# A change to a kernel

A Trainium2 kernel in raw Bass. Each change is traced through the code before it is run; then its result is given, and at the end why.

## The inputs

The reference program's inputs, by name, type and shape:

~~~text
x: float32 [16, 64, 128]
ctx_1024: float32 [16, 64, 128]
_lenS2: int32 [16]
mask_BxSxS2_ik0: int32 [16, 64, 64]
L0_xattn_wq: float32 [128, 128]
L0_xattn_bq: float32 [128]
L0_xattn_wk: float32 [128, 128]
L0_xattn_bk: float32 [128]
L0_xattn_wv: float32 [128, 128]
L0_xattn_bv: float32 [128]
L0_xattn_wo: float32 [128, 128]
L0_xattn_bo: float32 [128]
L0_ffn_router_w: float32 [4, 128, 4]
L0_ffn_router_b: float32 [4, 4]
L0_ffn_ln_g: float32 [4, 4, 128]
L0_ffn_ln_b: float32 [4, 4, 128]
L0_ffn_w1: float32 [4, 4, 128, 512]
L0_ffn_b1: float32 [4, 4, 512]
L0_ffn_w2: float32 [4, 4, 512, 128]
L0_ffn_b2: float32 [4, 4, 128]
L1_xattn_Wq: float32 [128, 128]
L1_xattn_bq: float32 [128]
L1_xattn_Wk: float32 [128, 128]
L1_xattn_bk: float32 [128]
L1_xattn_Wv: float32 [128, 128]
L1_xattn_bv: float32 [128]
L1_xattn_Wo: float32 [128, 128]
L1_xattn_bo: float32 [128]
L1_ffn_gate_w: float32 [128, 8]
L1_ffn_gate_b: float32 [8]
L1_ffn_w1: float32 [8, 128, 512]
L1_ffn_b1: float32 [8, 512]
L1_ffn_w2: float32 [8, 512, 128]
L1_ffn_b2: float32 [8, 128]
L2_xattn_wq: float32 [16, 8, 8]
L2_xattn_bq: float32 [16, 8]
L2_xattn_wk: float32 [16, 8, 8]
L2_xattn_bk: float32 [16, 8]
L2_xattn_wv: float32 [16, 8, 8]
L2_xattn_bv: float32 [16, 8]
L2_xattn_wo: float32 [128, 128]
L2_xattn_bo: float32 [128]
L2_ffn_Wr: float32 [128, 8]
L2_ffn_br: float32 [8]
L2_ffn_W1: float32 [8, 128, 512]
L2_ffn_b1: float32 [8, 512]
L2_ffn_W2: float32 [8, 512, 128]
L2_ffn_b2: float32 [8, 128]
L3_xattn_wq: float32 [128, 128]
L3_xattn_wk: float32 [128, 128]
L3_xattn_wv: float32 [128, 128]
L3_xattn_wo: float32 [128, 128]
L3_xattn_bo: float32 [128]
L3_ffn_Wq: float32 [128, 128]
L3_ffn_Wk: float32 [128, 128]
L3_ffn_Wv: float32 [128, 128]
L3_ffn_Wo: float32 [128, 128]
L3_ffn_g1: float32 [128]
L3_ffn_b1: float32 [128]
L3_ffn_g2: float32 [128]
L3_ffn_b2: float32 [128]
L3_ffn_Wg: float32 [128, 8]
L3_ffn_W1: float32 [8, 128, 64]
L3_ffn_W2: float32 [8, 64, 128]
~~~

## The kernel

This version passes the check below. Parts that the changes do not touch are left out, as marked.

~~~python
from contextlib import ExitStack
import concourse.bass as bass
from concourse import mybir
F32 = mybir.dt.float32
I32 = mybir.dt.int32
ALU = mybir.AluOpType
ACT = mybir.ActivationFunctionType
AX = mybir.AxisListType.X
P = 128
BATCH, SEQ = 16, 64
TILES = BATCH * SEQ // P
HEADS, HD = 16, 8
# ... lines 13 to 17 left out
NEG_CACHE = -1e30 / SCALE
CAPACITY = int(1.25 * BATCH * SEQ / 8)
LAYERS0, E0, E8 = 4, 4, 8
CACHE, SELF = 3, 4
# ... lines 22 to 28 stand in the diff
    with ExitStack() as ctx:
        def sb(name, shape, dt=F32):
            return ctx.enter_context(nc.sbuf_tensor(name, shape, dt))
        def sem(name):
            return ctx.enter_context(nc.semaphore(name))
# ... lines 34 to 43 left out
        ctxT = sb("ctxT", [P, TILES * P])
        keys_all = sb("keys_all", [P, 2, TILES * SEQ])
        cacheV = sb("cacheV", [SEQ, BATCH, P])
        nat = sb("nat", [P, 12, P])
        wat = sb("wat", [P, 20, P])
# ... lines 49 to 55 stand in the diff
        b2_l12 = sb("b2_l12", [E8, 2, P])
        w1c = sb("w1c", [P, E8, FF // E8])
        w2c = sb("w2c", [P, CH, P])
        esel = sb("esel", [E8, E8, FF // E8])
        ident = sb("ident", [P, P])
        ones = sb("ones", [P, P])
# ... lines 62 to 78 left out
        mask = sb("mask", [P, TILES, SEQ], I32)
        kill = [sb(f"kill{i}", [P, SEQ], I32) for i in range(2)]
        xn = [sb(f"xn{i}", [P, P]) for i in range(2)]
        stat = [sb(f"stat{i}", [P, 6]) for i in range(2)]
        mv = [sb(f"mv{i}", [P, 2]) for i in range(2)]
# ... lines 84 to 94 stand in the diff
        smax = sb("smax", [P, HEADS])
        rsum = sb("rsum", [P, HEADS])
        on = sb("on", [P, HEADS, HD])
        oT = sb("oT", [P, P])
# ... lines 99 to 110 left out
        seen = sb("seen", [P, TILES, E8])
        comb = sb("comb", [P, TILES, E8])
        combT = sb("combT", [E8, TILES * P])
        ps = ctx.enter_context(nc.psum_tensor("ps", [P, 8, 512], F32))
# ... lines 115 to 135 stand in the diff
        def kview(a, par):
            k = shape(a)[2]
            return kbd[par][:, 0:HEADS * k].rearrange("p (s j k) -> p s j k", s=2, k=k)
        def attention_tiles(a, eng, body):
# ... lines 140 to 150 left out
        def V(a, t):
            return TILES * a + t + 1
        def wait(eng, name, value):
            if not isinstance(value, int) or value > 0:
                eng.wait_ge(S[name], value)
        @block.sync
        def _(sp):
# ... lines 158 to 192 left out
            dst = out.rearrange("b s d -> (b s) d").rearrange("(t p) d -> p t d", p=P)
# ... lines 194 to 198 left out
        def _(pool):
            def ld(dst, src, s="in_bias"):
                pool.dma_start(dst, src).then_inc(S[s], 16)
# ... lines 202 to 211 left out
            pool.affine_select(out=m16[:], in_=m16[:], compare_op=ALU.is_ge, fill=0.0, base=0,
                               pattern=[[-HD, HEADS]], channel_multiplier=1).then_inc(S["c_id"], 1)
            pool.wait_ge(S["c_id"], 2)
            pool.affine_select(out=m16[:], in_=m16[:], compare_op=ALU.is_ge, fill=0.0, base=HD - 1,
                               pattern=[[HD, HEADS]], channel_multiplier=-1).then_inc(S["c_id"], 1)
            ld(bt_rows[0:64, 0, :], A["L0_ffn_b1"].rearrange("l e (c f) -> (l e c) f", f=P))
            ld(bt_rows[64:80, 0, :], A["L0_ffn_ln_g"].rearrange("l e h -> (l e) h"))
            ld(bt_rows[80:96, 0, :], A["L0_ffn_ln_b"].rearrange("l e h -> (l e) h"))
            ld(bt_rows[96:128, 0, :], A["L1_ffn_b1"].rearrange("e (c f) -> (e c) f", f=P))
            ld(bt_rows[0:32, 1, :], A["L2_ffn_b1"].rearrange("e (c f) -> (e c) f", f=P))
            for n, v in enumerate(("bq", "bk")):
                for a, w in enumerate((A[f"L0_xattn_{v}"], A[f"L1_xattn_{v}"], A[f"L2_xattn_{v}"].rearrange("h e -> (h e)"))):
# ... lines 224 to 239 stand in the diff
            ld(rw[:, 0:16].rearrange("p (l e) -> p l e", e=E0), A["L0_ffn_router_w"].rearrange("l h e -> h l e"))
            ld(rw[:, 16:24], A["L1_ffn_gate_w"])
            ld(rw[:, 24:32], A["L2_ffn_Wr"])
            ld(rw[:, 32:40], A["L3_ffn_Wg"])
# ... lines 244 to 246 left out
            pool.dma_start(cacheV[:], A["ctx_1024"].rearrange("b s d -> s b d")).then_inc(S["in_cv"], 16)
            pool.affine_select(out=tri[:], in_=ones[:], compare_op=ALU.is_ge, fill=0.0, base=0,
                               pattern=[[1, P]], channel_multiplier=-1).then_inc(S["c_pool"], 1)
            pool.affine_select(out=esel[:], in_=esel[:], compare_op=ALU.is_equal, fill=0.0, base=0,
                               pattern=[[-1, E8], [0, FF // E8]], channel_multiplier=1).then_inc(S["c_pool"], 1)
            pool.memset(epow[:, 0:TILES], -0.5).then_inc(S["c_pool"], 1)
            pool.memset(epow[:, TILES:2 * TILES], EPS).then_inc(S["c_pool"], 1)
            pool.memset(neg[:, 0:1], NEG_MASK).then_inc(S["c_pool"], 1)
            pool.memset(neg[:, 1:2], NEG_CACHE).then_inc(S["c_pool"], 1)
            pool.iota(order[:], pattern=[[-1, E8]], base=E8, channel_multiplier=0,
                      allow_small_or_imprecise_dtypes=True).then_inc(S["c_pool"], 1)
            pool.iota(iota_k[:], pattern=[[1, SEQ]], base=0, channel_multiplier=0,
                      allow_small_or_imprecise_dtypes=True).then_inc(S["c_pool"], 1)
# ... lines 260 to 273 stand in the diff
            def power(v, s, e, n, name, val):
                pool.wait_ge(S[name + "mv"], val)
                pool.tensor_tensor(e, v, epow[:, TILES:TILES + n], ALU.add).then_inc(S[name + "ve"], 1)
                pool.wait_ge(S[name + "ve"], val)
                pool.tensor_tensor(s, e, epow[:, 0:n], ALU.pow).then_inc(S[name + "rstd"], 1)
            def attention(a):
# ... lines 280 to 313 stand in the diff
            attention(0)
            norm(0)
            with pool.Fori(0, LAYERS0) as l:
                norm(l + 1)
# ... lines 318 to 321 left out
                for e in range(E0):
                    g = l * E0 + e
                    if e >= 2:
                        pool.wait_ge(S["e_h"], 8 * (g - 2) + 8)
# ... lines 326 to 334 left out
            for s in range(2):
                mult(keys_all[:, s], keys_all[:, s], past_k[:].rearrange("p t k -> p (t k)")).then_inc(S["c_cache"], 1)
            pool.wait_ge(S["in_cv"], 16)
            mult(cacheV[:], cacheV[:], past_v[0:SEQ, :, None].broadcast_to([SEQ, BATCH, P])).then_inc(S["c_cache"], 1)
            pool.wait_ge(S["c_cache"], 3)
# ... lines 340 to 343 left out
            pool.wait_ge(S["a_res"], TILES * 5)
            pool.tensor_tensor(x[:], x[:], cur[:], ALU.add).then_inc(S["l3_res"], 1)
        @block.scalar
        def _(act):
# ... lines 348 to 362 stand in the diff
                        wait(act, "a_s", V(a, f) - 2)
                        act.wait_ge(S["a_xT"], V(a, f))
                        turned = bankA[:, 0:P].rearrange("p (b k) -> p b k", b=2)
                        if a == SELF:
                            copy(xnT[par][:], turned[:, :, None, :].broadcast_to([P, 2, 2, SEQ])).then_inc(S["a_xT_sb"], 1)
                        else:
                            copy(xnT[par][:, :, 0, :], turned).then_inc(S["a_xT_sb"], 1)
                    if c is not None:
                        act.wait_ge(S["a_sub"], V(a, c))
                        pv = pview(a, par)
                        act.activation(pv, pv, ACT.Exp, scale=SCALE).then_inc(S["a_exp"], 1)
                    if f is not None:
                        if a >= CACHE:
                            wait(act, "a_kbd", V(a, f) - 2)
                        act.wait_ge(S["a_qk"], V(a, f))
                        q = bankA[:, 0:P].rearrange("p (s k) -> p s k", s=2)
                        for b in range(2):
                            r = slice(64 * b, 64 * b + 64)
                            if a < CACHE:
                                for s in range(2):
                                    last = act.activation(qT[par][r, s, r], q[r, s, :], ACT.Identity,
                                                          bias=bt[r, BQ + 2 * a + s:BQ + 2 * a + s + 1])
                            else:
                                copy(qT[par][r, :, r], q[r, :, :])
# ... lines 387 to 409 stand in the diff
                    act.wait_ge(S["n_T"], 2 * call + g + 1)
                    copy(dst[:, 512 * g:512 * g + 512], ps[:, 6 + g, :]).then_inc(S["n_T_sb"], 1)
            def gates(m, e):
                act.wait_ge(S["g_sub"], m + 1)
                act.activation(g_exp[:, :, 0:e], g_exp[:, :, 0:e], ACT.Exp).then_inc(S["g_ex"], 1)
            def gates_T(m, e):
                for g in range(2):
                    act.wait_ge(S["g_cT"], 2 * m + g + 1)
                    copy(combT[0:e, 512 * g:512 * g + 512], ps[0:e, 6 + g, :]).then_inc(S["g_cT_sb"], 1)
            def hidden(step, parity, col, func, first=False):
                if not first:
                    wait(act, "e_y", step - 1)
                for c in range(CH):
                    act.wait_ge(S["e_h"], 4 * step + c + 1)
                    act.activation(hs[parity][:, c, :], hid[c], func, bias=lay_b1[:, col + c:col + c + 1]).then_inc(S["e_h_sb"], 1)
            def biases(col, n, count, used=None):
                if used is not None:
                    act.wait_ge(S["e_h_sb"], used)
                    act.nop(nofuse=True)
# ... lines 429 to 434 stand in the diff
                biases(B1_L0 + 16 * l, 16, l + 1)
                gates(l, E0)
                for s in range(2 * E0):
                    hidden(8 * l + s, s % 2, s // 2 * CH, ACT.Gelu, first=(s < 2))
                    if s == 0:
# ... lines 440 to 445 stand in the diff
                biases(table, CH, laid, CH * base)
                hidden(base, 0, 0, ACT.Relu)
                gates_T(m, E8)
# ... lines 449 to 457 left out
            for s in range(2):
                for c in range(CH):
                    act.wait_ge(S["l3_h"], 4 * s + c + 1)
                    act.activation(hs[s][:, c, :], hid[c], ACT.Relu).then_inc(S["l3_h_sb"], 1)
                if s == 0:
                    gates_T(6, E8)
        @block.tensor
        def _(pe):
# ... lines 466 to 472 stand in the diff
                last = pe.transpose(ps[:, 5 + t // 4, (t % 4) * P:(t % 4 + 1) * P], ctx_tok[:, t, :], ident[:])
# ... lines 474 to 527 stand in the diff
                            ch = 4 * q + k
                            last = pe.transpose(ps[:, 4 + q % 2, k * P:(k + 1) * P], prob[par][:, ch * P:(ch + 1) * P], ident[:])
# ... lines 530 to 546 stand in the diff
                    pe.transpose(bankB[:, 256:384], on[:].rearrange("p h d -> p (h d)"), ident[:]).then_inc(S["a_oT"], 1)
                def out_y(p):
# ... lines 549 to 576 stand in the diff
                for g in range(2):
                    for k in range(4):
                        last = pe.transpose(ps[:, 6 + g, k * P:(k + 1) * P], src[:, 4 * g + k, :], ident[:])
# ... lines 580 to 603 left out
            def hidden(step, half, slot, loads, src, first=False):
                if half == 0:
                    pe.wait_ge(S["in_w1" + "ab"[slot]], loads)
                for c in range(CH):
                    if not first:
                        wait(pe, "e_h_sb", 4 * step + c - 3)
                    pe.matmul(hid[c], lhsT=w1s[slot][:, c * P:(c + 1) * P], rhs=src[:, 512 * half:512 * half + 512],
                              start=True, stop=True).then_inc(S["e_h"], 1)
            def outputs(step, half, slot, loads, first=False):
                pe.wait_ge(S["e_h_sb"], 4 * step + 4)
                if half == 0:
                    pe.wait_ge(S["in_w2" + "ab"[slot]], loads)
                if not first:
                    wait(pe, "e_acc", step - 1)
                for k in range(4):
                    for c in range(CH):
                        last = pe.matmul(ps[:, 4 + half, k * P:(k + 1) * P], lhsT=hs[half][:, c, k * P:(k + 1) * P],
# ... lines 621 to 626 stand in the diff
                turn_tokens(2 * l + 1, xh)
                router(curT, bass.ds(l * E0, E0), E0)
                for s in range(2 * E0 + 1):
                    if s < 2 * E0:
                        e = s // 2
                        if s % 2 == 0:
                            pe.wait_ge(S["e_xe"], E0 * l + e + 1)
                        hidden(8 * l + s, s % 2, e % 2, 16 * (2 * l + e // 2 + 1), xe[e % 2], first=(s == 0))
                    if s == 0:
                        gates_T(l, E0)
                        gated_bias(b2_l0[:, bass.ds(l, 1), :].rearrange("e o h -> e (o h)"), E0)
                    else:
                        outputs(8 * l + s - 1, (s - 1) % 2, (s - 1) // 2 % 2, 16 * (2 * l + (s - 1) // 4 + 1), first=(s < 3))
                pe.wait_ge(S["g_init"], l + 1)
# ... lines 641 to 646 stand in the diff
                hidden(base, 0, 0, 16 * (base // 4 + 1), xhT)
                if m == 4:
                    rank()
# ... lines 650 to 676 left out
            for s in range(2):
# ... lines 678 to 689 left out
                last.then_inc(S["l3_y"], 1)
        @block.vector
        def _(dve):
            def link(ins, name, value):
                ins.then_inc(S[name], 1)
                dve.wait_ge(S[name], value)
            dve.wait_ge(S["c_id"], 3)
            dve.tensor_reduce(m8[:], m16[:].rearrange("p (i j) -> p j i", j=HEADS // 2), AX, ALU.add).then_inc(S["c_dve"], 1)
            dve.wait_ge(S["in_wt"], 16 * 20)
            for n in range(3):
                dve.tensor_tensor(nat[:, 4 + n, :].rearrange("p (h d) -> p h d", d=HD),
# ... lines 701 to 707 stand in the diff
                r = slice(64 * b, 64 * b + 64)
                dve.tensor_copy(len_half[r, :], len_f[r, :].rearrange("p (t b) -> p b t", b=2)[:, b]).then_inc(S["c_past"], 1)
            dve.wait_ge(S["c_past"], 2)
            dve.tensor_tensor(past_k[:], iota_k[:, None, :].broadcast_to([P, TILES, SEQ]),
                              len_half[:, :, None].broadcast_to([P, TILES, SEQ]), ALU.is_lt).then_inc(S["c_past"], 1)
            dve.tensor_tensor(past_v[:], iota_p[:, 0:1].broadcast_to([P, BATCH]), len_f[:], ALU.is_lt).then_inc(S["c_past"], 1)
            dve.tensor_scalar(kill_cache[:], iota_k[:], len_max[:, 0:1], None, ALU.is_ge).then_inc(S["c_past"], 1)
            dve.wait_ge(S["in_x"], 16)
            dve.wait_ge(S["in_mask"], 16)
            def attention(a):
                src = cur if a == SELF else x
                def stats(t, par):
                    link(dve.bn_stats(stat[par][:], src[:, bass.ds(t, 1), :].rearrange("p o d -> p (o d)")), "a_stat", V(a, t))
                    dve.nop(nofuse=True)
                    dve.bn_aggr(mv[par][:], stat[par][:]).then_inc(S["a_mv"], 1)
                def normal(t, par):
                    dve.wait_ge(S["a_mv"], V(a, t))
                    dve.wait_ge(S["a_rstd"], V(a, t))
                    wait(dve, "a_xT", V(a, t) - 2)
                    o = dve.tensor_scalar(xn[par][:], src[:, bass.ds(t, 1), :].rearrange("p o d -> p (o d)"),
# ... lines 728 to 739 stand in the diff
                                               0, None, ALU.is_equal), "a_kill", c + 1)
                        dve.nop(nofuse=True)
                        link(dve.copy_predicated(s, kill[par][:, None, None, :].broadcast_to(full),
                                                 neg[:, 0:1, None, None].broadcast_to(full)), "a_masked", c + 1)
# ... lines 744 to 749 left out
                    if a > 0 or not isinstance(c, int) or c >= 1:
                        dve.wait_ge(S["a_pT"], GROUP_BASE[a] + (GROUPS[a] * (c - 1) + 1 if not isinstance(c, int) or c >= 1 else 0))
                    dve.tensor_tensor(pview(a, par), s, mx[:, :, :, None].broadcast_to([P, n, j, k]), ALU.subtract
                                      ).then_inc(S["a_sub"], 1)
                def out_norm(p):
                    dve.wait_ge(S["a_o"], V(a, p))
                    o = bankB[:, 0:HEADS * (HD + 1)].rearrange("p (h w) -> p h w", w=HD + 1)
# ... lines 757 to 780 stand in the diff
                        dve.wait_ge(S["a_bo"], V(a, p))
# ... lines 782 to 801 stand in the diff
                for t in range(TILES):
                    last = dve.bn_stats(stat8[:, t, :], src[:, t, :])
                link(last, "n_stat", k + 1)
                dve.nop(nofuse=True)
# ... lines 806 to 812 left out
            def gate(m, e, bias, ranked=False):
                full = [P, TILES, e]
# ... lines 815 to 882 left out
            link(dve.tensor_tensor(x[:], x[:], cur[:], ALU.add), "l0_x", 1)
            for a, m, base in ((1, 4, STEP_L1), (2, 5, STEP_L2)):
# ... lines 885 to 896 left out
                dve.wait_ge(S["e_acc"], base + 2 * E8)
            attention(CACHE)
            norm(7, x, cur).then_inc(S["n_done"], 1)
# ... lines 900 to 908 stand in the diff
            for s in range(2):
                for c in range(CH):
                    k = 4 * s + c
                    dve.wait_ge(S["l3_h_sb"], k + 1)
                    dve.wait_ge(S["l3_gate"], k + 1)
                    dve.tensor_tensor(hs[s][:, c, :], ps[:, 4 + k % 2, :], hs[s][:, c, :], ALU.mult).then_inc(S["l3_gated"], 1)
                dve.wait_ge(S["l3_res"], 1)
                dve.wait_ge(S["l3_y"], s + 1)
                dve.tensor_tensor(x[:, 4 * s:4 * s + 4, :], ps[:, 6 + s, :].rearrange("p (t d) -> p t d", d=P),
                                  x[:, 4 * s:4 * s + 4, :], ALU.add).then_inc(S["l3_x"], 1)
BIAS_LOADS = 5 + 12 + 1 + 3 + 4 + 4 + 3 + 4 + 3
GATE_LINKS = 17
def kernel(**inputs):
# ... lines 922 to 931 left out
    shape = tuple(inputs["x"].shape)
# ... lines 933 to 936 left out
~~~

## The check

Each version is built for the chip and then run in the instruction-level simulator with its race detector on. The run must end, and the outputs must be finite and agree with the reference within bounds. A version can fail by a data race, a semaphore race, a deadlock, NaN or inf, wrong values, a read of memory that it has not written, or a refusal by the build. The simulator fills memory that was never written with NaN and refuses most reads of bytes that still belong to an earlier tile.

## Change 1, to the kernel above

~~~diff
--- before.py
+++ after.py
@@ -22,7 +22,7 @@
 GROUPS = [2, 2, 2, 4, 2]
 GROUP_BASE = [TILES * sum(GROUPS[:a]) for a in range(5)]
 B1_L0, LNG_L0, LNB_L0, B1_L1 = 0, 64, 80, 96
-B1_L2, BQ, BK = 128, 160, 166
+B1_L2, BQ, BK, BV = 128, 160, 166, 172
 STEP_L1 = 2 * LAYERS0 * E0
 STEP_L2 = STEP_L1 + 2 * E8
 def build(nc, A, out):
@@ -49,7 +49,10 @@
         rows8 = sb("rows8", [P, 3, HD])
         bt_rows = sb("bt_rows", [P, 2, P])
         bt = sb("bt", [P, 256])
-        bcast = sb("bcast", [P, 11, P])
+        bcast = sb("bcast", [P, 4, P])
+        bo = sb("bo", [1, 4, P])
+        out_bias = sb("out_bias", [P, 4, P])
+        bv_wide = sb("bv_wide", [P, 3, P])
         rbias = sb("rbias", [P, 4 * E0 + 2 * E8])
         rw = sb("rw", [P, 4 * E0 + 3 * E8])
         b2_l0 = sb("b2_l0", [E0, LAYERS0, P])
@@ -84,11 +87,10 @@
         ve = [sb(f"ve{i}", [P, 1]) for i in range(2)]
         rstd = [sb(f"rstd{i}", [P, 1]) for i in range(2)]
         xnT = [sb(f"xnT{i}", [P, 2, 2, SEQ]) for i in range(2)]
-        kvT = [sb(f"kvT{i}", [P, 2, 2, SEQ]) for i in range(2)]
         qT = [sb(f"qT{i}", [P, 2, P]) for i in range(2)]
         kT = [sb(f"kT{i}", [P, 2, SEQ]) for i in range(2)]
         kbd = [sb(f"kbd{i}", [P, HEADS * P]) for i in range(2)]
-        vbd = [sb(f"vbd{i}", [P, 2, HEADS // 2, 2 * (HD + 1)]) for i in range(2)]
+        vbd = sb("vbd", [P, BATCH, HEADS // 2, 2 * (HD + 1)])
         vca = [sb(f"vca{i}", [P, 2, HEADS, HD + 1]) for i in range(2)]
         prob = [sb(f"prob{i}", [P, HEADS * P]) for i in range(2)]
         probT = sb("probT", [P, HEADS, P])
@@ -115,21 +117,21 @@
         hid = [ps[:, c, :] for c in range(4)]
         bankA, bankB = ps[:, 6, :], ps[:, 7, :]
         names = """in_x in_ctx in_wt in_bias in_w2nd in_mask in_w1a in_w1b in_w2a in_w2b
-            c_id0 c_id c_pool c_dve c_bd c_past c_cache c_wT c_w_sb c_bT c_b_sb c_cT c_c_sb
+            c_id0 c_id c_pool c_dve c_bd c_past c_cache c_wT c_w_sb c_bvw c_bT c_b_sb c_cT c_c_sb
             a_stat a_mv a_ve a_rstd a_xn a_xT a_xT_sb a_qk a_qk_sb a_kv a_kbd a_vpast a_v a_s a_kill a_masked a_max a_sub a_exp
             a_pT a_pT_sb a_o a_rs a_on a_oT a_oT_sb a_y a_res a_aff
             n_stat n_mv n_ve n_rstd n_aff n_done n_T n_T_sb g_logits g_ln g_sub g_ex g_comb g_rank g_cT g_cT_sb g_b2 g_init
-            k_ps k_sb a_bo e_xe e_h e_h_sb e_y e_acc l0_x l3_res l3_gate l3_gated l3_h l3_h_sb l3_y l3_x stored""".split()
+            k_ps k_sb v_ps v_sb ob_ps ob_sb a_vm a_bo e_xe e_h e_h_sb e_y e_acc l0_x l3_res l3_gate l3_gated l3_h l3_h_sb l3_y l3_x stored""".split()
         names += ["in_cv", 'g_csum', 'lay_pool', 'lay_act']
         S = {n: sem(n) for n in names}
         block = ctx.enter_context(nc.Block())
         def shape(a):
             return (4, 4, P) if a == CACHE else (2, 8, SEQ)
-        def sview(a):
+        def sview(a, par):
             n, j, k = shape(a)
-            return ps[:, 0:n, :].rearrange("p i (j k) -> p i j k", k=k)
-        def vps(a):
-            return bankA[:, 2 * P:4 * P] if a == CACHE else ps[:, 2, 0:2 * P]
+            b0 = 0 if a == CACHE else 2 * par
+            return ps[:, b0:b0 + n, :].rearrange("p i (j k) -> p i j k", k=k)
+        tile_values = bankA[:, 2 * P:4 * P]
         def pview(a, par):
             n, j, k = shape(a)
             return prob[par][:, 0:HEADS * k].rearrange("p (i j k) -> p i j k", i=n, k=k)
@@ -224,16 +226,15 @@
                     row0 = 32 + 6 * n + 2 * a
                     for half in range(2):
                         ld(bt_rows[row0:row0 + 2, 1, 64 * half:64 * half + 64], w.rearrange("(s d) -> s d", s=2))
+            for a, w in enumerate((A["L0_xattn_bv"], A["L1_xattn_bv"], A["L2_xattn_bv"].rearrange("h e -> (h e)"))):
+                ld(bt_rows[44 + a:45 + a, 1, :], w.rearrange("(a n) -> a n", a=1))
             def every(v):
                 return v.partition_broadcast(P)
             ld(len_i[:], every(A["_lenS2"]))
-            ld(bcast[:, 0, :], every(A["L0_xattn_bv"]))
-            ld(bcast[:, 1, :], every(A["L1_xattn_bv"]))
-            ld(bcast[:, 2, :], every(A["L2_xattn_bv"].rearrange("h e -> (h e)")))
             for n, v in enumerate(("g1", "b1", "g2", "b2")):
-                ld(bcast[:, 3 + n, :], every(A[f"L3_ffn_{v}"]))
+                ld(bcast[:, n, :], every(A[f"L3_ffn_{v}"]))
             for l in range(4):
-                ld(bcast[:, 7 + l, :], every(A[f"L{l}_xattn_bo"]))
+                ld(bo[:, l, :], A[f"L{l}_xattn_bo"].rearrange("(a n) -> a n", a=1))
             ld(rbias[:, 0:16], every(A["L0_ffn_router_b"].rearrange("l e -> (l e)")))
             ld(rbias[:, 16:24], every(A["L1_ffn_gate_b"]))
             ld(rbias[:, 24:32], every(A["L2_ffn_br"]))
@@ -260,14 +261,14 @@
             pool.iota(iota_p[:], pattern=[[0, 1]], base=0, channel_multiplier=1,
                       allow_small_or_imprecise_dtypes=True).then_inc(S["c_pool"], 1)
             for i in range(2):
-                pool.memset(vbd[i][:], 0.0).then_inc(S["c_pool"], 1)
                 pool.memset(vca[i][:], 1.0).then_inc(S["c_pool"], 1)
-            pool.wait_ge(S["c_pool"], 13)
-            for i in range(2):
-                pool.memset(vbd[i][0:SEQ, :, :, HD:HD + 1], 1.0).then_inc(S["c_pool"], 1)
-                pool.memset(vbd[i][SEQ:P, :, :, 2 * HD + 1:2 * HD + 2], 1.0).then_inc(S["c_pool"], 1)
-            pool.wait_ge(S["c_pool"], 17)
-            pool.wait_ge(S["c_c_sb"], 2)
+            pool.memset(vbd[:], 0.0).then_inc(S["c_pool"], 1)
+            pool.wait_ge(S["c_pool"], 12)
+            pool.memset(vbd[0:SEQ, :, :, HD:HD + 1], 1.0).then_inc(S["c_pool"], 1)
+            pool.memset(vbd[SEQ:P, :, :, 2 * HD + 1:2 * HD + 2], 1.0).then_inc(S["c_pool"], 1)
+            pool.wait_ge(S["c_pool"], 14)
+            pool.wait_ge(S["c_b_sb"], 1)
+            pool.tensor_copy(bv_wide[:], bt[:, BV:BV + 3, None].broadcast_to([P, 3, P])).then_inc(S["c_bvw"], 1)
             pool.wait_ge(S["c_dve"], 1)
             def mult(o, a, b):
                 return pool.tensor_tensor(o, a, b, ALU.mult)
@@ -280,34 +281,34 @@
                 def body(f, s, c, p, nn, par):
                     if f is not None:
                         wait(pool, "a_s", V(a, f) - 2)
-                        if a < CACHE:
-                            tile = ctxT[:, bass.ds(f * P, P)].rearrange("p (b k) -> p b k", b=2)
-                            pool.tensor_copy(kvT[par][:], tile[:, :, None, :].broadcast_to([P, 2, 2, SEQ])).then_inc(S["a_kv"], 1)
                         kv, full = kview(a, par), [P, 2, HEADS // 2, SEQ]
                         hm = m8[:, None, :, None].broadcast_to(full)
                         if a <= CACHE:
                             old = keys_all[:, :, bass.ds(f * SEQ, SEQ)]
                             last = mult(kv[:, :, :, 0:SEQ], old[:, :, None, :].broadcast_to(full), hm)
-                        if a >= CACHE:
-                            pool.wait_ge(S["a_qk_sb"], V(a, f))
-                            k0 = SEQ if a == CACHE else 0
-                            last = mult(kv[:, :, :, k0:k0 + SEQ], kT[par][:, :, None, :].broadcast_to(full), hm)
-                        last.then_inc(S["a_kbd"], 1)
+                        if a < CACHE:
+                            last.then_inc(S["a_kbd"], 1)
                         if a != SELF:
                             pool.wait_ge(S["a_xn"], V(a, f))
                             tile = x[:, bass.ds(f, 1), :]
-                            pool.tensor_tensor(tile, tile, bcast[:, 7 + a:8 + a, :], ALU.add).then_inc(S["a_bo"], 1)
+                            pool.tensor_tensor(tile, tile, out_bias[:, a:a + 1, :], ALU.add).then_inc(S["a_bo"], 1)
+                    if nn is not None:
+                        o = 1 - par
+                        power(mv[o][:, 1:2], rstd[o][:], ve[o][:], 1, "a_", V(a, nn))
+                    if f is not None and a >= CACHE:
+                        pool.wait_ge(S["a_qk_sb"], V(a, f))
+                        k0 = SEQ if a == CACHE else 0
+                        mult(kv[:, :, :, k0:k0 + SEQ], kT[par][:, :, None, :].broadcast_to(full), hm).then_inc(S["a_kbd"], 1)
                     if c is not None and a == CACHE:
                         wait(pool, "a_o", V(a, c) - 2)
                         pool.nop(nofuse=True)
                         pool.tensor_copy(vca[par][0:SEQ, :, :, 0:HD],
                                          cacheV[:, bass.ds(c * 2, 2), :].rearrange("k b (h d) -> k b h d", d=HD)
                                          ).then_inc(S["a_vpast"], 1)
-                    if nn is not None:
-                        o = 1 - par
-                        power(mv[o][:, 1:2], rstd[o][:], ve[o][:], 1, "a_", V(a, nn))
                 if a < CACHE:
                     pool.wait_ge(S["k_sb"], 2 * (a + 1))
+                if a < SELF:
+                    pool.wait_ge(S["ob_sb"], a + 1)
                 attention_tiles(a, pool, body)
             def norm(k):
                 power(mv8[:, :, 1], rstd8[:], ve8[:], TILES, "n_", k + 1)
@@ -348,15 +349,37 @@
             def copy(o, i):
                 return act.activation(o, i, ACT.Copy)
             act.wait_ge(S["c_bT"], 1)
-            copy(bt[:], ps[:, 4, 0:256]).then_inc(S["c_b_sb"], 1)
+            copy(bt[:], bankB[:, 0:256]).then_inc(S["c_b_sb"], 1)
             act.wait_ge(S["c_b_sb"], 1)
             for g in range(2):
                 act.wait_ge(S["c_cT"], g + 1)
                 copy(ctxT[:, 512 * g:512 * g + 512], ps[:, 5 + g, :]).then_inc(S["c_c_sb"], 1)
-            for g in range(3):
+            def weights(g):
                 act.wait_ge(S["c_wT"], g + 1)
-                dst = wat[:, [0, 8, 12][g]:[0, 8, 12][g] + 4, :]
-                copy(dst, ps[:, g, :].rearrange("p (m n) -> p m n", n=P)).then_inc(S["c_w_sb"], 1)
+                slot = [0, 8, 12][g]
+                copy(wat[:, slot:slot + 4, :], (bankB if g else ps[:, 0, :]).rearrange("p (m n) -> p m n", n=P)
+                     ).then_inc(S["c_w_sb"], 1)
+            def context(a):
+                act.wait_ge(S["k_ps"], a + 1)
+                for s in range(2):
+                    if a == CACHE:
+                        copy(keys_all[:, s], ps[:, 4 + s, :]).then_inc(S["k_sb"], 1)
+                    else:
+                        act.activation(keys_all[:, s], ps[:, 4 + s, :], ACT.Identity,
+                                       bias=bt[:, BK + 2 * a + s:BK + 2 * a + s + 1]).then_inc(S["k_sb"], 1)
+                if a < CACHE:
+                    for g in range(4):
+                        act.wait_ge(S["v_ps"], 4 * a + g + 1)
+                        for half in range(2):
+                            r = slice(64 * half, 64 * half + 64)
+                            v = ps[r, g, :].rearrange("p (b c g d) -> p b c g d", b=4, g=2, d=HD)[:, :, :, half, :]
+                            last = copy(vbd[r, 4 * g:4 * g + 4, :, (HD + 1) * half:(HD + 1) * half + HD], v)
+                        last.then_inc(S["v_sb"], 1)
+                act.wait_ge(S["ob_ps"], a + 1)
+                copy(out_bias[:, a, :], bankA[:, 0:P]).then_inc(S["ob_sb"], 1)
+            weights(0)
+            act.wait_ge(S["c_pool"], 14)
+            context(0)
             def attention(a):
                 def body(f, s, c, p, nn, par):
                     if f is not None:
@@ -387,23 +410,19 @@
                         if a >= CACHE:
                             last = copy(kT[par][:], bankA[:, P:2 * P].rearrange("p (s k) -> p s k", s=2))
                         last.then_inc(S["a_qk_sb"], 1)
+                    def turned_probs(q):
+                        act.wait_ge(S["a_pT"], GROUP_BASE[a] + GROUPS[a] * c + q + 1)
+                        copy(probT[:, 4 * q:4 * q + 4, :], ps[:, 4 + q % 2, :].rearrange("p (c n) -> p c n", n=P)
+                             ).then_inc(S["a_pT_sb"], 1)
+                    if c is not None:
+                        wait(act, "a_o", V(a, c) - 1)
+                        turned_probs(0)
                     if p is not None:
                         act.wait_ge(S["a_oT"], V(a, p))
                         copy(oT[:], bankB[:, 256:384]).then_inc(S["a_oT_sb"], 1)
                     if c is not None:
-                        wait(act, "a_o", V(a, c) - 1)
-                        for q in range(GROUPS[a]):
-                            act.wait_ge(S["a_pT"], GROUP_BASE[a] + GROUPS[a] * c + q + 1)
-                            copy(probT[:, 4 * q:4 * q + 4, :], ps[:, 4 + q % 2, :].rearrange("p (c n) -> p c n", n=P)
-                                 ).then_inc(S["a_pT_sb"], 1)
-                if a <= CACHE:
-                    act.wait_ge(S["k_ps"], a + 1)
-                    for s in range(2):
-                        if a == CACHE:
-                            copy(keys_all[:, s], ps[:, s, :]).then_inc(S["k_sb"], 1)
-                        else:
-                            act.activation(keys_all[:, s], ps[:, s, :], ACT.Identity,
-                                           bias=bt[:, BK + 2 * a + s:BK + 2 * a + s + 1]).then_inc(S["k_sb"], 1)
+                        for q in range(1, GROUPS[a]):
+                            turned_probs(q)
                 attention_tiles(a, act, body)
             def transposed(call, dst):
                 for g in range(2):
@@ -429,6 +448,8 @@
                 act.activation(lay_b1[:, 0:n], bt[:, bass.ds(col, n)], ACT.Copy).then_inc(S["lay_act"], 1)
                 act.wait_ge(S["lay_act"], count)
             attention(0)
+            context(1)
+            weights(1)
             with act.Fori(0, LAYERS0) as l:
                 transposed(2 * l, curT)
                 transposed(2 * l + 1, xhT)
@@ -440,6 +461,9 @@
                         gates_T(l, E0)
             for a, m, base, table in ((1, 4, STEP_L1, B1_L1), (2, 5, STEP_L2, B1_L2)):
                 attention(a)
+                context(a + 1)
+                if a == 1:
+                    weights(2)
                 transposed(m + 4, xhT)
                 gates(m, E8)
                 laid = LAYERS0 + E8 * (m - 4) + 1
@@ -466,7 +490,7 @@
             pe.wait_ge(S["c_id"], 3)
             pe.wait_ge(S["in_bias"], 16 * BIAS_LOADS)
             for n in range(2):
-                last = pe.transpose(ps[:, 4, n * P:(n + 1) * P], bt_rows[:, n, :], ident[:])
+                last = pe.transpose(bankB[:, n * P:(n + 1) * P], bt_rows[:, n, :], ident[:])
             last.then_inc(S["c_bT"], 1)
             pe.wait_ge(S["in_ctx"], 16)
             for t in range(TILES):
@@ -474,54 +498,83 @@
                 if t % 4 == 3:
                     last.then_inc(S["c_cT"], 1)
             pe.wait_ge(S["in_wt"], 16 * 20)
-            pe.wait_ge(S["c_bd"], 3)
-            for m in range(12):
-                last = pe.transpose(ps[:, m // 4, (m % 4) * P:(m % 4 + 1) * P], nat[:, m, :], ident[:])
-                if m % 4 == 3:
-                    last.then_inc(S["c_wT"], 1)
-            pe.wait_ge(S["c_w_sb"], 3)
+            def weights(g):
+                if g == 1:
+                    pe.wait_ge(S["c_bd"], 3)
+                for m in range(4):
+                    last = pe.transpose((bankB if g else ps[:, 0, :])[:, m * P:(m + 1) * P], nat[:, 4 * g + m, :], ident[:])
+                last.then_inc(S["c_wT"], 1)
+            def context(a):
+                wk, wv, wo = (wat[:, 4 * a + n, :] for n in (1, 2, 3))
+                seqs = ctxT[:].rearrange("p (t b k) -> p b t k", b=2, k=SEQ)
+                for s in range(2):
+                    for b in range(2):
+                        last = pe.matmul(ps[64 * b:64 * b + 64, 4 + s, :].rearrange("p (t k) -> p t k", k=SEQ),
+                                         lhsT=(ident if a == CACHE else wk)[:, 64 * s:64 * s + 64], rhs=seqs[:, b],
+                                         start=True, stop=True)
+                last.then_inc(S["k_ps"], 1)
+                if a < CACHE:
+                    for b in range(BATCH):
+                        for half in range(2):
+                            last = pe.matmul(ps[64 * half:64 * half + 64, b // 4, (b % 4) * P:(b % 4 + 1) * P],
+                                             lhsT=ctxT[:, SEQ * b:SEQ * b + SEQ], rhs=wv, start=True, stop=True)
+                        if b % 4 == 3:
+                            last.then_inc(S["v_ps"], 1)
+                    if a == 0:
+                        pe.wait_ge(S["c_bvw"], 1)
+                    pe.matmul(bankA[:, 0:P], lhsT=bv_wide[:, a, :], rhs=wo, start=True, stop=False)
+                pe.matmul(bankA[:, 0:P], lhsT=ones[0:1, :], rhs=bo[:, a, :], start=(a == CACHE), stop=True
+                          ).then_inc(S["ob_ps"], 1)
+            def context_read(a):
+                pe.wait_ge(S["k_sb"], 2 * a + 2)
+                if a < CACHE:
+                    pe.wait_ge(S["v_sb"], 4 * a + 4)
+                pe.wait_ge(S["ob_sb"], a + 1)
+            weights(0)
+            pe.wait_ge(S["c_w_sb"], 1)
             pe.wait_ge(S["c_c_sb"], 2)
             pe.wait_ge(S["c_b_sb"], 1)
+            context(0)
+            context_read(0)
             def attention(a):
                 wq, wk, wv, wo = (wat[:, 4 * a + n, :] for n in range(4))
                 def front_x(f, par):
                     pe.wait_ge(S["a_xn"], V(a, f))
                     wait(pe, "a_qk_sb", V(a, f) - 1)
-                    if a == CACHE:
-                        wait(pe, "a_v", V(a, f) - 2)
+                    if a >= CACHE:
+                        wait(pe, "a_v", TILES * (a - CACHE) + f - 1)
                     pe.transpose(bankA[:, 0:P], xn[par][:], ident[:]).then_inc(S["a_xT"], 1)
                 def front_qk(f, par):
-                    pe.wait_ge(S["a_xT_sb"], V(a, f))
                     for n, w in enumerate((wq, wk) if a >= CACHE else (wq,)):
                         for s in range(2):
                             for b in range(2):
                                 last = pe.matmul(bankA[64 * b:64 * b + 64, n * P + 64 * s:n * P + 64 * s + 64],
                                                  lhsT=w[:, 64 * s:64 * s + 64], rhs=xnT[par][:, b, 0, :], start=True, stop=True)
                     last.then_inc(S["a_qk"], 1)
-                def score(s, o, f):
+                def new_values(s, o):
+                    for b in range(2):
+                        dst = tile_values[:, b * P:(b + 1) * P]
+                        if a == CACHE:
+                            last = pe.matmul(dst[SEQ:P, :], lhsT=xnT[o][:, b, 0, :], rhs=wv, start=True, stop=True)
+                        else:
+                            last = pe.matmul(dst, lhsT=xnT[o][:, b, :, :].rearrange("p d k -> p (d k)"), rhs=wv,
+                                             start=True, stop=True)
+                    last.then_inc(S["a_vm"], 1)
+                def score(s, o):
                     pe.wait_ge(S["a_kbd"], V(a, s))
-                    wait(pe, "a_sub", V(a, s) - 1)
-                    wait(pe, "a_v", V(a, s) - 1)
-                    if a == CACHE and f is not None:
-                        pe.wait_ge(S["a_qk_sb"], V(a, f))
-                    if a < CACHE:
-                        pe.wait_ge(S["a_kv"], V(a, s))
-                    src = kvT[o] if a < CACHE else xnT[o]
-                    for b in range(2):
-                        if a == CACHE:
-                            pe.matmul(vps(a)[SEQ:P, b * P:(b + 1) * P], lhsT=src[:, b, 0, :], rhs=wv, start=True, stop=True)
-                        else:
-                            pe.matmul(vps(a)[:, b * P:(b + 1) * P], lhsT=src[:, b, :, :].rearrange("p d k -> p (d k)"),
-                                      rhs=wv, start=True, stop=True)
+                    pe.wait_ge(S["a_qk_sb"], V(a, s))
+                    if a == CACHE:
+                        wait(pe, "a_sub", V(a, s) - 1)
+                    else:
+                        wait(pe, "a_sub", V(a, s) - 2)
                     kv, (n, j, k) = kview(a, o), shape(a)
                     for i in range(n):
                         half, h0 = i * j // 8, i * j % 8
-                        last = pe.matmul(sview(a)[:, i, :, :], lhsT=qT[o][:, half, :], rhs=kv[:, half, h0:h0 + j, :],
+                        last = pe.matmul(sview(a, o)[:, i, :, :], lhsT=qT[o][:, half, :], rhs=kv[:, half, h0:h0 + j, :],
                                          start=True, stop=True)
                     last.then_inc(S["a_s"], 1)
-                def turn(c, par):
-                    pe.wait_ge(S["a_exp"], V(a, c))
-                    for q in range(GROUPS[a]):
+                def turn(c, par, groups):
+                    for q in groups:
                         done = GROUP_BASE[a] + GROUPS[a] * c + q
                         wait(pe, "a_pT_sb", done - 1)
                         for k in range(4):
@@ -530,17 +583,21 @@
                         last.then_inc(S["a_pT"], 1)
                 def values(p, o):
                     pe.wait_ge(S["a_pT_sb"], GROUP_BASE[a] + GROUPS[a] * (p + 1))
-                    pe.wait_ge(S["a_v"], V(a, p))
+                    if a >= CACHE:
+                        pe.wait_ge(S["a_v"], TILES * (a - CACHE) + p + 1)
                     if a == CACHE:
                         pe.wait_ge(S["a_vpast"], p + 1)
                     wait(pe, "a_res", V(a, p) - 1)
                     chunks = 4 * GROUPS[a]
                     w = HEADS * (HD + 1) // chunks
-                    v = vca[o] if a == CACHE else vbd[o]
+                    def v(b, c):
+                        if a == CACHE:
+                            return vca[o][:, b, c, :]
+                        return vbd[:, bass.ds(2 * p + b, 1), c, :].rearrange("p o w -> p (o w)")
                     for c in range(chunks):
                         for b in range(2):
                             last = pe.matmul(bankB[64 * b:64 * b + 64, w * c:w * c + w], lhsT=probT[:, c, 64 * b:64 * b + 64],
-                                             rhs=v[:, b, c, :], start=True, stop=True)
+                                             rhs=v(b, c), start=True, stop=True)
                     last.then_inc(S["a_o"], 1)
                 def out_T(p):
                     pe.wait_ge(S["a_on"], V(a, p))
@@ -549,28 +606,27 @@
                     pe.wait_ge(S["a_oT_sb"], V(a, p))
                     pe.matmul(bankB[:, 384:512], lhsT=oT[:], rhs=wo, start=True, stop=True).then_inc(S["a_y"], 1)
                 def body(f, s, c, p, nn, par):
+                    if s is not None:
+                        score(s, 1 - par)
                     if f is not None:
                         front_x(f, par)
                     if p is not None:
                         values(p, 1 - par)
                     if f is not None:
+                        pe.wait_ge(S["a_xT_sb"], V(a, f))
+                    if s is not None and a >= CACHE:
+                        new_values(s, 1 - par)
+                    if f is not None:
                         front_qk(f, par)
+                    if c is not None:
+                        pe.wait_ge(S["a_exp"], V(a, c))
+                        turn(c, par, (0,))
                     if p is not None:
                         out_T(p)
-                    if s is not None:
-                        score(s, 1 - par, f)
+                    if c is not None:
+                        turn(c, par, range(1, GROUPS[a]))
                     if p is not None:
                         out_y(p)
-                    if c is not None:
-                        turn(c, par)
-                if a <= CACHE:
-                    seqs = ctxT[:].rearrange("p (t b k) -> p b t k", b=2, k=SEQ)
-                    for s in range(2):
-                        for b in range(2):
-                            last = pe.matmul(ps[64 * b:64 * b + 64, s, :].rearrange("p (t k) -> p t k", k=SEQ),
-                                             lhsT=(ident if a == CACHE else wk)[:, 64 * s:64 * s + 64], rhs=seqs[:, b],
-                                             start=True, stop=True)
-                    last.then_inc(S["k_ps"], 1)
                 attention_tiles(a, pe, body)
                 pe.wait_ge(S["a_res"], TILES * (a + 1))
             def turn_tokens(call, src):
@@ -621,6 +677,10 @@
                                          rhs=w2s[slot][:, c, :], start=(c == 0), stop=(c == CH - 1))
                 last.then_inc(S["e_y"], 1)
             attention(0)
+            context(1)
+            weights(1)
+            context_read(1)
+            pe.wait_ge(S["c_w_sb"], 2)
             with pe.Fori(0, LAYERS0) as l:
                 pe.wait_ge(S["n_done"], l + 2)
                 turn_tokens(2 * l, cur)
@@ -641,6 +701,11 @@
             for a, m, base in ((1, 4, STEP_L1), (2, 5, STEP_L2)):
                 pe.wait_ge(S["e_acc"], base)
                 attention(a)
+                context(a + 1)
+                if a == 1:
+                    weights(2)
+                context_read(a + 1)
+                pe.wait_ge(S["c_w_sb"], 3)
                 pe.wait_ge(S["n_done"], m + 2)
                 turn_tokens(m + 4, xh)
                 router(xhT, slice(16 + 8 * (m - 4), 24 + 8 * (m - 4)), E8)
@@ -701,7 +766,7 @@
                                   rows8[:, n:n + 1, :].broadcast_to([P, HEADS, HD]),
                                   m16[:, :, None].broadcast_to([P, HEADS, HD]), ALU.mult).then_inc(S["c_bd"], 1)
             dve.wait_ge(S["in_bias"], 16 * BIAS_LOADS)
-            dve.wait_ge(S["c_pool"], 17)
+            dve.wait_ge(S["c_pool"], 14)
             link(dve.tensor_copy(len_f[:], len_i[:]), "c_dve", 2)
             link(dve.tensor_reduce(len_max[:], len_f[:], AX, ALU.max), "c_dve", 3)
             for b in range(2):
@@ -728,12 +793,12 @@
                                           mv[par][:, 0:1], rstd[par][:, 0:1], ALU.subtract, ALU.mult)
                     if a == SELF:
                         link(o, "a_aff", 2 * t + 1)
-                        link(dve.tensor_tensor(xn[par][:], xn[par][:], bcast[:, 3, :], ALU.mult), "a_aff", 2 * t + 2)
-                        o = dve.tensor_tensor(xn[par][:], xn[par][:], bcast[:, 4, :], ALU.add)
+                        link(dve.tensor_tensor(xn[par][:], xn[par][:], bcast[:, 0, :], ALU.mult), "a_aff", 2 * t + 2)
+                        o = dve.tensor_tensor(xn[par][:], xn[par][:], bcast[:, 1, :], ALU.add)
                     o.then_inc(S["a_xn"], 1)
                 def softmax_head(c, par):
                     dve.wait_ge(S["a_s"], V(a, c))
-                    s, (n, j, k) = sview(a), shape(a)
+                    s, (n, j, k) = sview(a, par), shape(a)
                     full = [P, n, j, SEQ]
                     if a == 1:
                         link(dve.tensor_scalar(kill[par][:], mask[:, bass.ds(c, 1), :].rearrange("p o k -> p (o k)"),
@@ -757,24 +822,20 @@
                     link(dve.reciprocal(rsum[:], o[:, :, HD]), "a_rs", V(a, p))
                     dve.tensor_tensor(on[:], o[:, :, 0:HD], rsum[:, :, None].broadcast_to([P, HEADS, HD]), ALU.mult
                                       ).then_inc(S["a_on"], 1)
-                def value_slot(c, o):
-                    dve.wait_ge(S["a_s"], V(a, c))
-                    wait(dve, "a_o", V(a, c) - (2 if a == CACHE else 1))
-                    ps_v = vps(a)
+                def value_slot(s, o):
+                    dve.wait_ge(S["a_vm"], TILES * (a - CACHE) + s + 1)
                     if a == CACHE:
-                        last = dve.tensor_copy(vca[o][SEQ:P, :, :, 0:HD],
-                                               ps_v[SEQ:P, :].rearrange("p (b h d) -> p b h d", b=2, d=HD))
+                        wait(dve, "a_o", V(a, s) - 2)
+                        dve.tensor_copy(vca[o][SEQ:P, :, :, 0:HD],
+                                        tile_values[SEQ:P, :].rearrange("p (b h d) -> p b h d", b=2, d=HD)
+                                        ).then_inc(S["a_v"], 1)
                     else:
                         for half in range(2):
                             r = slice(64 * half, 64 * half + 64)
-                            dst = vbd[o][r, :, :, (HD + 1) * half:(HD + 1) * half + HD]
-                            v = ps_v[r, :].rearrange("p (b c g d) -> p b c g d", b=2, g=2, d=HD)[:, :, :, half, :]
-                            if a == SELF:
-                                last = dve.tensor_copy(dst, v)
-                            else:
-                                bv = bcast[r, a, :].rearrange("p (c g d) -> p c g d", g=2, d=HD)[:, None, :, half, :]
-                                last = dve.tensor_tensor(dst, v, bv.broadcast_to([SEQ, 2, HEADS // 2, HD]), ALU.add)
-                    last.then_inc(S["a_v"], 1)
+                            last = dve.tensor_copy(vbd[r, bass.ds(2 * s, 2), :, (HD + 1) * half:(HD + 1) * half + HD],
+                                                   tile_values[r, :].rearrange("p (b c g d) -> p b c g d", b=2, g=2, d=HD)
+                                                   [:, :, :, half, :])
+                        last.then_inc(S["a_v"], 1)
                 def residual(p):
                     dve.wait_ge(S["a_y"], V(a, p))
                     if a != SELF:
@@ -782,20 +843,18 @@
                     tile = src[:, bass.ds(p, 1), :].rearrange("p o d -> p (o d)")
                     dve.tensor_tensor(tile, bankB[:, 384:512], tile, ALU.add).then_inc(S["a_res"], 1)
                 def body(f, s, c, p, nn, par):
-                    if c is not None and a == CACHE:
-                        value_slot(c, par)
                     if c is not None:
                         softmax_head(c, par)
-                    if p is not None:
-                        out_norm(p)
-                    if c is not None and a != CACHE:
-                        value_slot(c, par)
                     if nn is not None:
                         stats(nn, 1 - par)
                     if p is not None:
-                        residual(p)
+                        out_norm(p)
+                    if s is not None and a >= CACHE:
+                        value_slot(s, 1 - par)
                     if nn is not None:
                         normal(nn, 1 - par)
+                    if p is not None:
+                        residual(p)
                 attention_tiles(a, dve, body)
                 dve.wait_ge(S["a_res"], TILES * (a + 1))
             def norm(k, src, dst):
@@ -900,9 +959,9 @@
             dve.wait_ge(S["n_done"], 8)
             attention(SELF)
             link(norm(8, cur, xh), "n_aff", TILES + 2)
-            for v, op in ((5, ALU.mult), (6, ALU.add)):
+            for v, op in ((2, ALU.mult), (3, ALU.add)):
                 last = dve.tensor_tensor(xh[:], xh[:], bcast[:, v:v + 1, :].broadcast_to([P, TILES, P]), op)
-                if v == 5:
+                if v == 2:
                     link(last, "n_aff", TILES + 3)
             last.then_inc(S["n_done"], 1)
             gate(6, E8, None)
~~~

### Trace

1. Hunks in order.
   - BV=172 is added.
   - `bcast` shrinks to 4 rows; `bo`, `out_bias` and `bv_wide` are new.
   - `kvT` goes; `vbd` becomes one tensor over BATCH.
   - Semaphores c_bvw, v_ps, v_sb, ob_ps, ob_sb and a_vm are new.
   - `sview` gains a parity (banks 0-1 or 2-3, all four for CACHE). `tile_values` is bank 6, columns 256:512.
   - Pool: bv loads go to `bt_rows`, c_pool is recounted, `power` moves ahead of the new-key multiply.
   - ACT and PE: `weights(g)` and `context(a)` are split out between layers, and attention bodies are reordered.
   - DVE: `value_slot` moves from c to s, and `bcast` indices shift.

2. Load counts. BIAS_LOADS is 39. Three bv loads and four bo loads remain, so the total is unchanged. The bq/bk rows end at 32+6+4+1=43, so rows 44..46 are free. After the transpose they are columns 128+44=172=BV. The `bcast` indices 0,1 (g1,b1) and 2,3 (g2,b2) match the loads.

3. c_pool. tri 1, esel 2, epow 4, neg 6, order 7, iota_k 8, iota_p 9, vca 11, vbd 12. The wait for 12 precedes the two ones-columns, and 14 follows. DVE and ACT wait for 14. Whether an omitted line waits for 17 is not visible.

4. Moving bv algebraically. Is the bias still right? Probabilities sum to one after the `rsum` division, so bv passes through as bv·Wo. `bv_wide` holds bv[k] on partition k for all 128 columns, and the matmul with `wo` gives that row on every token. The second matmul, `ones[0:1, :]` against `bo[:, a, :]`, accumulates into the same region with start=False. CACHE uses start=True alone. PE waits for c_bvw once, and all three columns are written by that one copy. Values hold.

5. Startup banks. `bt` is turned in bank 7, context in 5 and 6, weights(0) in 0. Before context(0) writes banks 0-6, PE waits c_w_sb 1, c_c_sb 2 and c_b_sb 1. ACT drains bank 0 before c_w_sb, so nothing overlaps there.

6. context between layers. PE ends attention(a) with a_res ≥ 8(a+1), which follows every turn, score and copy of the layer. ACT's overwrite of `keys_all` and `vbd` is behind k_ps and v_ps, which PE raises later than that wait. For batch 4g..4g+3, `v` on partitions 64·half has shape [64,4,8,8], equal to the `vbd` slice. `context_read` waits for 2a+2, 4a+4 and a+1, matching two, four and one increments. The weights also line up: nat 4..7 go to wat 8..11 for layer 2 after c_bd 3, and nat 8..11 to wat 12..15 before CACHE's wo is used.

7. Space. `vbd` grows 4608 bytes, `kvT` frees 2048, `bcast` frees 3584, and the new tensors take 5632: about 4.5 KiB more per partition. The whole cannot be formed, and growth is small.

8. Deadlock in the pipeline. `attention_tiles` is left out; the names and parities indicate f=i, s=i-1, c=i-2, p=i-3, nn=i+1. At a middle trip i=5, PE runs score(4), front_x(5), values(2), new_values(4), front_qk(5), turn(3, group 0), out_T(2), the remaining groups, out_y(2). DVE's softmax_head(3) needs score(3), from the previous trip. out_norm(2) needs values(2). value_slot(4) needs a_vm, and normal(6) needs Pool's power, which now comes before Pool's wait for a_qk_sb(5). ACT does turned_probs(0) before oT, matching PE's group 0 before out_T. No cycle appears.

9. `prob` and score banks. For a≠CACHE, score(4) uses banks 2·o and waits a_sub for tile 2, the previous user of that parity. CACHE waits for tile 3. DVE's overwrite of `prob` waits for the first turn of c-1, which follows every turn of c-2. These hold.

10. Bank 6 for a ≥ CACHE. It carries xT (0:128), q and k (0:256) and `tile_values` (256:512). Three engines touch it: PE writes, ACT reads, DVE reads. The Trainium skill's PSUM page says two engines may not access one bank and 32-partition quadrant together, even at disjoint columns. Order must therefore hold for the bank, not merely the columns.

11. Trip i=5, CACHE (a=3), PE stream:
   - front_x(5) waits a_qk_sb for tile 4 and `a_v` ≥ 0+5-1=4, so value_slot(3) has finished. The transpose is safe from ACT and DVE.
   - `pe.wait_ge(S["a_xT_sb"], V(a, f))` then covers ACT's xT read before new_values.
   - new_values(4) writes `tile_values` and raises a_vm to 5.
   - front_qk(5) follows at once. Its own wait was removed, and its first line is the loop issuing matmuls into `bankA[64 * b:64 * b + 64, ...]`.

12. DVE on that trip: `dve.wait_ge(S["a_vm"], TILES * (a - CACHE) + s + 1)`, that is 5, then a_o ≥ 3·8+5-2=27, which values(2) already raised. It then reads `tile_values[SEQ:P, :]`, bank 6, partitions 64..127. front_qk with b=1 writes partitions 64..127 of the same bank. Does any wait order the two? The only a_v wait by front_x is for tile 3, and the wait for tile 4 comes at front_x(6). Between a_vm and front_qk PE waits for nothing. So DVE's read and PE's q/k matmuls are unordered on one bank and its two upper quadrants.

13. Could timing or a transitive path order them? DVE reaches value_slot only after a_vm, which PE raises just before front_qk, and neither side returns a signal. The first overlapping trip is s=0, f=1. In SELF the read covers all partitions and conflicts likewise.

14. ACT side. After a_qk, ACT copies q and kT from bank 6 with no wait for a_v, while DVE may still read `tile_values`. That is a second unordered pair on the bank, two reads, which the PSUM page also counts as a collision. The removed code had DVE's value read ordered before front_x of the next trip, and had the value matmuls after a_qk_sb(f).

15. Remaining: `values` for CACHE waits a_v p+1 and a_vpast. For SELF, `vbd` slots 2s and 2s+1 are written once each and read after a_v. These hold.

16. Weighing. Counts, layouts, bias algebra and the startup and inter-layer banks trace clean. The single fault is bank 6 in layers CACHE and SELF: front_qk's writes are not ordered with value_slot's read. The byte ranges are disjoint, so a purely byte-wise detector would let it go; that is the remaining room for a pass. The forecast is a data race by PSUM bank conflict, met first at CACHE's second tile.

Verdict before the run: it fails with a data race (chance of passing: 17 in 100).

### Result

The version was refused by the build.

~~~text
AssertionError: matmul with a register-addressed operand needs every operand at partition 0; out starts at partition 64
  line 630, in attention: attention_tiles(a, pe, body)
  line 149, in attention_tiles: body(t + 2, t + 1, t, t - 1, t + 3, 1)
  line 614, in body: values(p, 1 - par)
  line 599, in values: last = pe.matmul(bankB[64 * b:64 * b + 64, w * c:w * c + w], lhsT=probT[:, c, 64 * b:64 * b + 64],
~~~

## Trying a fix

The message refuses a matmul in `values`: one operand is addressed by a register, and `out` starts at partition 64. The change made `v(b, c)` read `vbd[:, bass.ds(2 * p + b, 1), c, :]`, with `p` the loop's `t - 1`; the old `vbd[o]` was static. For `b = 1`, `bankB[64 * b:...]` starts at 64, while `b = 0` passed. A repair must start every operand at partition 0. Issuing `b = 1` first over all 128 token columns gives rows 64 to 127 their sums; `b = 0` then overwrites rows 0 to 63. This keeps the one `vbd` without staging copies. No other printed matmul pairs a register with partition 64. Step 12's bank 6 conflict is mended too: `front_qk` must wait for `a_v` of tile f - 1.

~~~diff
--- before.py
+++ after.py
@@ -546,4 +546,6 @@
                     pe.transpose(bankA[:, 0:P], xn[par][:], ident[:]).then_inc(S["a_xT"], 1)
                 def front_qk(f, par):
+                    if a >= CACHE:
+                        wait(pe, "a_v", TILES * (a - CACHE) + f)
                     for n, w in enumerate((wq, wk) if a >= CACHE else (wq,)):
                         for s in range(2):
@@ -596,6 +598,6 @@
                         return vbd[:, bass.ds(2 * p + b, 1), c, :].rearrange("p o w -> p (o w)")
                     for c in range(chunks):
-                        for b in range(2):
-                            last = pe.matmul(bankB[64 * b:64 * b + 64, w * c:w * c + w], lhsT=probT[:, c, 64 * b:64 * b + 64],
+                        for b in (1, 0):
+                            last = pe.matmul(bankB[0:64 * b + 64, w * c:w * c + w], lhsT=probT[:, c, 0:64 * b + 64],
                                              rhs=v(b, c), start=True, stop=True)
                     last.then_inc(S["a_o"], 1)
~~~

Both matmuls now start at partition 0, and the second, with `start=True`, replaces the unwanted upper half in queue order. The new wait asks for `value_slot(f - 1)`, which needs only `new_values` and earlier work of the trip, so no cycle closes. No tile grows. The risks are a detector that objects to the overwrite, and faults behind the refusal, such as the register-addressed DVE writes at partition 64 in SELF. Chance of passing: 66 in 100.

The patched version passed the check.

The run confirms that `values` builds and that the check accepts the overwrite in queue order; it was not run on a chip. The patch cures the refusal. `front_qk` gives up its overlap with `value_slot`; no run tested that hunk alone. "Must" is too strong for `front_qk`: moving the `tile_values` copy behind `a_qk_sb` of tile f is another place. It is too strong for the repair as well: a fixed address for the rhs, such as a staging copy gives, also meets the rule. The half that the second matmul replaces is the lower one, rows 0 to 63, not the upper. "Needs only" is false: `softmax_head` before it needs the previous trip's `score`.

## Why change 1 failed

The rule is the builder's, stated by its message: once the address of one operand of a matmul lies in a register, a start partition other than 0 on any of its operands, output included, is refused. Before the change `v[:, b, c, :]` indexed one of two fixed buffers, so the upper output was allowed. The second matmul may replace rows of the first because, by the Trainium skill's TensorE page, matmuls complete in program order.

On a chip. The build refuses this version, so no program exists and nothing reaches a chip.

The trace in hindsight. Step 15 stopped short: "For SELF, `vbd` slots 2s and 2s+1 are written once each and read after a_v. These hold." That is true of the order, but the new rhs was not checked as an operand. The register slice and the output's start both stood in the printed `values`; the builder's rule is stated only by the message. Step 16 is therefore false where it says "The single fault is bank 6", and its forecast of a data race missed the refusal.

Step 7 miscounted: `vbd` goes from 2304 to 9216 bytes per partition, a growth of 6912. The freed 5632 bytes cancel the new tensors, so the net is 6912 bytes, not about 4.5 KiB.

Steps 11 to 14 named a real gap in bank 6 by the PSUM page's bank-and-quadrant rule. The refusal came before any simulation, so no run shows whether the race detector would report it. The patched version closes it, for ACT's copies too, since they follow `a_qk`.

To carry over. When a change gives any operand of a matmul a register address, such as a slice indexed with a loop register, check the start partition of all of that matmul's operands, output included; this builder refuses any that is not 0.
